# A change to a kernel

A Trainium2 kernel in Tile for eight cores. Each change is traced through the code before it is run; then its result is given, and at the end why.

## The inputs

From the reference program:

~~~python
kernel_name = 'mk_flamingo_gated_d2_seqx_r4_9e6c19'
~~~

The reference program's inputs, by name, type and shape, before any split over the cores:

~~~text
x: bfloat16 [4, 512, 256]
ctx_2048: bfloat16 [4, 512, 512]
g_xattn: bfloat16 [2]
g_ffn: bfloat16 [2]
L0_xattn_w_qkv: bfloat16 [768, 256]
L0_xattn_w_proj: bfloat16 [256, 256]
L0_xattn_b_proj: bfloat16 [256]
L0_ffn_Win: bfloat16 [256, 64]
L0_ffn_bin_: bfloat16 [64]
L0_ffn_W1: bfloat16 [64, 16]
L0_ffn_b1: bfloat16 [64, 16]
L0_ffn_W2: bfloat16 [64, 16]
L0_ffn_b2: bfloat16 [64]
L0_ffn_Wout: bfloat16 [64, 256]
L0_ffn_bout: bfloat16 [256]
L1_xattn_Wq: bfloat16 [256, 1024]
L1_xattn_Wkv: bfloat16 [512, 2048]
L1_xattn_null_kv: bfloat16 [2, 64]
L1_xattn_Wout: bfloat16 [1024, 256]
L1_xattn_ln_scale: bfloat16 [256]
L1_xattn_ln_bias: bfloat16 [256]
L1_ffn_Wg: bfloat16 [256, 8]
L1_ffn_bg: bfloat16 [8]
L1_ffn_W1: bfloat16 [8, 256, 1024]
L1_ffn_W2: bfloat16 [8, 1024, 256]
L1_ffn_W3: bfloat16 [8, 256, 1024]
~~~

## The kernel

This version passes the check below. Parts that the changes do not touch are left out, as marked.

~~~python
from contextlib import ExitStack
import concourse.bass as bass
import concourse.tile as tile
from concourse import mybir, masks
from concourse.dve_ops import TENSOR_MUL_SAT
BF = mybir.dt.bfloat16
F32 = mybir.dt.float32
FH = mybir.dt.float16
I32 = mybir.dt.int32
U32 = mybir.dt.uint32
ACT = mybir.ActivationFunctionType
ALU = mybir.AluOpType
AX = mybir.AxisListType
ET = mybir.EngineType
# ... lines 15 to 21 left out
def input_shard_spec():
    return {"x": (PAIR, None, None), "ctx_2048": (PAIR, None, None)}
def forward(tc, ins, mine, outer, psS, psO, psM, safe):
    nc = tc.nc
    DT = BF if safe else FH
    es = ExitStack()
    cst = es.enter_context(tc.sbuf_pool(name="cst", bufs=1))
    wk = es.enter_context(tc.sbuf_pool(name="wk", bufs=1))
    sm = es.enter_context(tc.sbuf_pool(name="sm", bufs=4))
    att_cm = tc.sbuf_pool(name="att", bufs=1)
    at = att_cm.__enter__()
    early_cm = tc.sbuf_pool(name="early", bufs=1, side="right")
# ... lines 34 to 46 stand in the diff
    half = pid % 2
    xv = ins["x"][0].rearrange("(n t p) d -> n p t d", n=2, p=128)
    xin = cst.tile([128, 4, 256], BF, name="xin")
    ctx = ea.tile([128, 4, 512], BF, name="ctx")
# ... lines 51 to 60 stand in the diff
    zc1 = cst.tile([128, 1], F32, name="zc1")
    dv.memset(zc1[:], 0.0)
    junk = cst.tile([128, 1], F32, name="junk")
    ac.activation(junk[:], zc1[:], ACT.Exp)
    wkv = ea.tile([128, 4, 2048], BF, name="wkv")
    for c0 in (0, 1024, 512, 1536):
        nc.sync.dma_start(out=wkv[:, :, c0:c0 + 512], in_=ins["L1_xattn_Wkv"].rearrange("(c p) f -> p c f", p=128)[:, :, c0:c0 + 512])
    def load(pool, name, shape, src, p0=None):
# ... lines 69 to 82 stand in the diff
    nc.sync.dma_start(out=nkc[0:64, :], in_=ins["L1_xattn_null_kv"][0].unsqueeze(1))
    nc.sync.dma_start(out=nkc[64:128, :], in_=ins["L1_xattn_null_kv"][0].unsqueeze(1))
    nvb = load(cst, "nvb", [16, 64], ins["L1_xattn_null_kv"][1].partition_broadcast(16))
    lns = load(ea, "lns", [128, 256], ins["L1_xattn_ln_scale"].partition_broadcast(128))
    lnb = load(ea, "lnb", [128, 256], ins["L1_xattn_ln_bias"].partition_broadcast(128))
    wg = load(cst, "wg", [128, 2, 8], ins["L1_ffn_Wg"].rearrange("(k p) e -> p k e", p=128))
    bgb = load(cst, "bgb", [128, 8], ins["L1_ffn_bg"].partition_broadcast(128))
    wo1 = load(cst, "wo1", [128, 8, 256], ins["L1_xattn_Wout"].rearrange("(k p) d -> p k d", p=128))
    W1, W3, W2 = [], [], []
    for e in range(8):
        W1.append(load(cst, f"mw1_{e}", [128, 2, 1024], ins["L1_ffn_W1"][e].rearrange("(k p) h -> p k h", p=128)))
        if e < 4:
            W3.append(load(cst, f"mw3_{e}", [128, 2, 1024], ins["L1_ffn_W3"][e].rearrange("(k p) h -> p k h", p=128)))
    vaug = at.tile([128, 8, 16, 32], BF, name="vaug")
    ident = cst.tile([128, 128], BF, name="ident")
# ... lines 98 to 117 stand in the diff
    iof = cst.tile([128, 256], BF, name="iof")
    io8 = cst.tile([128, 8], F32, name="io8")
    ios = cst.tile([128, 2], F32, name="ios")
    onesh = cst.tile([128, 128], FH, name="onesh")
    ltrih = cst.tile([128, 128], FH, name="ltrih")
    rk0 = cst.tile([128, 256], BF, name="rk0")
    rk1 = cst.tile([128, 128], BF, name="rk1")
    def late_consts():
        gp.iota(iof[:], [[1, 256]], base=0, channel_multiplier=0, allow_small_or_imprecise_dtypes=True)
        gp.iota(io8[:], [[1, 8]], base=0, channel_multiplier=0, allow_small_or_imprecise_dtypes=True)
        gp.iota(ios[:], [[256, 2]], base=1, channel_multiplier=2, allow_small_or_imprecise_dtypes=True)
        gp.iota(sel4[:], [[-32, 4]], base=0, channel_multiplier=1, allow_small_or_imprecise_dtypes=True)
        gp.tensor_scalar(sel4[:], sel4[:], 0.0, None, ALU.is_equal)
        gp.tensor_copy(onesh[:], ones[:])
        yield
        gp.affine_select(ltrih[:], onesh[:], [[1, 128]], ALU.is_gt, 0.0, base=0, channel_multiplier=-1)
        gp.tensor_tensor(rk1[:], ltrih[:], ltrih[:], ALU.add)
        gp.tensor_tensor(rk1[:], rk1[:], ident[:], ALU.add)
        yield
        gp.tensor_copy(rk0[:, 0:128], rk1[:])
        gp.tensor_scalar(rk0[:, 128:256], ones[:], 2.0, None, ALU.mult)
        yield
    def stats(src, eps):
        st = sm.tile([128, 6], F32, name="st")
        mv = sm.tile([128, 2], F32, name="mv")
        ve = sm.tile([128, 1], F32, name="ve")
        rs = sm.tile([128, 1], F32, name="rs")
        dv.bn_stats(st[:], src)
        dv.bn_aggr(mv[:], st[:])
# ... lines 147 to 268 stand in the diff
    k1T = at.tile([128, 8, 512], DT, name="k1T")
    v1 = at.tile([128, 4, 16, 65], DT, name="v1")
    nkb = cst.tile([128, 8, 16], BF, name="nkb")
# ... lines 272 to 288 stand in the diff
        gp.memset(nkb[:], 0.0)
        for t in range(8):
            gp.tensor_copy(nkb[0:64, t, 2 * t:2 * t + 1], nkc[0:64, :])
            gp.tensor_copy(nkb[64:128, t, 2 * t + 1:2 * t + 2], nkc[64:128, :])
        nvt = ea.tile([16, 16, 65], BF, name="nvt")
        gp.memset(nvt[:], 1.0)
        yield
        for h in range(16):
            gp.tensor_copy(nvt[:, h, 0:64], nvb[:])
        gp.affine_select(nvx[:], nvt[:], [[1, 16], [0, 65]], ALU.is_equal, 0.0, base=0, channel_multiplier=-1)
        yield
    if safe:
        idf = cst.tile([128, 128], F32, name="idf")
        dv.tensor_copy(idf[:], ident[:])
# ... lines 303 to 306 left out
        selh = cst.tile([128, 16], F32, name="selh")
        dv.tensor_tensor(selh[:], selc[:, 0, 0:16], selc[:, 1, 0:16], ALU.add)
        dv.tensor_tensor(selh[:], selh[:], selc[:, 2, 0:16], ALU.add)
        dv.tensor_tensor(selh[:], selh[:], selc[:, 3, 0:16], ALU.add)
        def neg_max_rows(mx, name):
            mp = cst.tile([128, 4, 32], F32, name="mp")
# ... lines 313 to 319 stand in the diff
            return mT
        def max0(qt):
            mx = cst.tile([128, 16], F32, name="mx0")
            for h in range(16):
                ft, g, eo = h // 8, (h % 8) // 2, h % 2
                S = psS.tile([128, 2, 512], F32, name="Sm", tag="s")
                q = qz[32 * g:32 * g + 32, ft, qt, eo, :]
                mm(S[:, 0, :], q, ctxT[32 * g:32 * g + 32, ft, :], start=True, stop=True)
                mm(S[:, 1, :], q, kT[32 * g:32 * g + 32, ft, :], start=True, stop=True)
# ... lines 329 to 335 stand in the diff
            dv.tensor_copy(nl[:], pn[:, 0:16])
            mx = cst.tile([128, 16], F32, name="mx1")
            for t in range(8):
                for o in range(2):
                    S = psS.tile([128, 2, 512], F32, name="Sm", tag="s")
                    mm(S[:, 0, :], q1[64 * o:64 * o + 64, t, :], k1T[64 * o:64 * o + 64, t, :], start=True, stop=True)
                    dv.tensor_reduce(mx[:, 2 * t + o:2 * t + o + 1], S[:, 0, :], AX.X, ALU.max)
# ... lines 343 to 349 left out
    def keys0(kt, ft):
        return ctxT[:, ft, 128 * kt:128 * kt + 128] if kt < 4 else kT[:, ft, 128 * (kt - 4):128 * (kt - 4) + 128]
    class Tile0:
        def __init__(s, qt, kp, f):
            s.qt, s.kp, s.f = qt, kp, f
        def scores(s):
            ft, g2 = s.f // 2, s.f % 2
            s.S = psS.tile([128, 2, 2, 256], F32, name="S", tag="s")
            for kk in range(2):
                for gi in range(2):
                    g = 2 * g2 + gi
                    mm(s.S[:, gi, kk, :], keys0(2 * s.kp + kk, ft)[32 * g:32 * g + 32, :],
                       qz[32 * g:32 * g + 32, ft, s.qt, :, :], start=True, stop=not safe, skip_group_check=safe)
                    if safe:
                        for eo in range(2):
                            h = 8 * ft + 2 * g + eo
                            mm(s.S[:, gi, kk, 128 * eo:128 * eo + 128], selh[32 * g:32 * g + 32, h:h + 1].to_broadcast([32, 128]),
                               M0[s.qt][32 * g:32 * g + 32, :], start=False, stop=(eo == 1), skip_group_check=True)
        def exp(s):
            s.P = at.tile([128, 2, 2, 2, 128], BF, name="P", tag="P", bufs=3)
            ac.activation(s.P[:].rearrange("p a b c d -> p (a b c d)"), s.S[:].rearrange("p a b c -> p (a b c)"), ACT.Exp, scale=0.25)
        def av(s):
            qt, kp, f = s.qt, s.kp, s.f
            if kp == 0 and f == 0:
                O0[qt] = psO.tile([128, 4, 128], F32, name="O0", tag="o")
                mm(O0[qt][:].rearrange("p a b -> p (a b)"), zrow[:, 0:128], zrow[:, 0:512], start=True, stop=False, skip_group_check=True)
            O = O0[qt]
            for kk in range(2):
                for j in range(4):
                    mm(O[32 * j:32 * j + 32, f, :], vaug[:, 2 * kp + kk, 4 * f + j, :], s.P[:, j // 2, kk, j % 2, :],
                       start=False, stop=(kp == 3 and f == 3 and kk == 1), skip_group_check=True)
            if kp == 3:
                if f == 0:
                    OnL0[qt] = wk.tile([128, 4, 128], FH, name="On", bufs=2)
                zs = wk.tile([128, 128], F32, name="zs", bufs=2)
                dv.stream_shuffle(zs[:], O[:, f, :], SHUF)
                dv.reciprocal(zr0[qt][:, f, :], zs[:])
                dv.tensor_tensor(OnL0[qt][:, f, :], O[:, f, :], zr0[qt][:, f, :], ALU.mult)
    O0 = {}
    O1 = {}
    class Tile1:
        def __init__(s, qt, t):
            s.qt, s.t = qt, t
        def scores(s):
            q1 = q1s[s.qt]
            s.S = psS.tile([128, 2, 4, 128], F32, name="S1", tag="s")
            for kt in range(4):
                for o in range(2):
                    mm(s.S[:, o, kt, :], k1T[64 * o:64 * o + 64, s.t, 128 * kt:128 * kt + 128], q1[64 * o:64 * o + 64, s.t, :],
                       start=True, stop=not safe, skip_group_check=safe)
                    if safe:
                        h = 2 * s.t + o
                        mm(s.S[:, o, kt, :], selh[64 * o:64 * o + 32, h:h + 1].to_broadcast([32, 128]), M1[s.qt][64 * o:64 * o + 32, :],
                           start=False, stop=True, skip_group_check=True)
# ... lines 404 to 410 stand in the diff
                    mm(pn[0:16, 0:128], idf[0:16, 0:16], M1[s.qt][0:16, :], start=False, stop=True, skip_group_check=True)
                pnT[s.qt] = wk.tile([16, 128], BF, name="pnT")
                ac.activation(pnT[s.qt][:], pn[0:16, 0:128], ACT.Exp, scale=0.125)
            s.P = at.tile([128, 2, 4, 128], BF, name="P1", tag="P", bufs=3)
            ac.activation(s.P[:].rearrange("p a b c -> p (a b c)"), s.S[:].rearrange("p a b c -> p (a b c)"), ACT.Exp, scale=0.125)
        def av(s):
            qt = s.qt
            if s.t == 0:
                OnL1[qt] = wk.tile([128, 16, 64], DT, name="On1")
            for o in range(2):
# ... lines 421 to 423 left out
                if h == a:
                    Ot = psO.tile([128, 512], F32, name="O1", tag="o")
                    O1[gi] = Ot
                    mm(Ot[:, 0:65 * (b - a)], pnT[qt][:], nvx[:, a:b, :], start=True, stop=False, skip_group_check=True)
                Ov = O1[gi][:, 0:65 * (b - a)].rearrange("p (h c) -> p h c", c=65)
                for kt in range(4):
                    mm(Ov[:, h - a, :], s.P[:, o, kt, :], v1[:, kt, h, :], start=False, stop=(h == b - 1 and kt == 3), skip_group_check=True)
                if h == b - 1:
# ... lines 432 to 435 left out
                    dv.tensor_tensor(OnL1[qt][:, a:b, :], Ov[:, :, 0:64], zr[:, 0:b - a].unsqueeze(2).to_broadcast([128, b - a, 64]), ALU.mult)
# ... lines 437 to 441 left out
    def out_transposes(qt, gi):
        if gi == 0:
            OTs[qt] = wk.tile([128, 8, 128], DT, name="OT")
        a, b = BATCH[gi]
        Onf = OnL1[qt][:].rearrange("p h d -> p (h d)")
        transpose_to(lambda p: dv.tensor_copy(OTs[qt][:, a:b, :], p), [Onf[:, 128 * k:128 * k + 128] for k in range(a, b)])
# ... lines 448 to 506 stand in the diff
        mm(pp[:, 0:256], OTs[qt][:, 7, :], wo1[:, 7, :], start=False, stop=True)
        mv, rs = stats(pp[:, 0:256], 1e-6)
        a1 = wk.tile([128, 256], F32, name="a1")
        dv.scalar_tensor_tensor(a1[:], pp[:, 0:256], mv[:, 0:1], gsc[:], ALU.subtract, ALU.mult)
        x3 = wk.tile([128, 256], F32, name="x3")
# ... lines 512 to 525 stand in the diff
        dv.tensor_tensor(lg[:], pl[:, 0:8], bgb[:], ALU.add)
        mx = sm.tile([128, 8], F32, name="mx")
        ix = sm.tile([128, 8], U32, name="ix")
        dv.max_with_indices(mx[:], ix[:], lg[:])
        ixf = sm.tile([128, 2], F32, name="ixf")
        dv.tensor_copy(ixf[:], ix[:, 0:2])
        oh1 = sm.tile([128, 8], F32, name="oh1")
        dv.tensor_scalar(oh1[:], io8[:], ixf[:, 0:1], None, ALU.is_equal)
        oh2 = sm.tile([128, 8], F32, name="oh2")
        dv.tensor_scalar(oh2[:], io8[:], ixf[:, 1:2], None, ALU.is_equal)
        M = sm.tile([128, 8], BF, name="M")
        dv.tensor_tensor(M[:], oh1[:], oh2[:], ALU.add)
# ... lines 538 to 540 left out
        ac.activation(th[:], dm[:], ACT.Tanh, scale=0.5)
        yield
        w1 = sm.tile([128, 1], F32, name="w1")
        dv.tensor_scalar(w1[:], th[:], 0.5, 0.5, ALU.mult, ALU.add)
        w2 = sm.tile([128, 1], F32, name="w2")
        dv.tensor_scalar(w2[:], th[:], -0.5, 0.5, ALU.mult, ALU.add)
        w8 = sm.tile([128, 8], F32, name="w8")
        dv.tensor_scalar(w8[:], oh1[:], w1[:], None, ALU.mult)
        dv.scalar_tensor_tensor(w8[:], oh2[:], w2[:], w8[:], ALU.mult, ALU.add)
        dv.scalar_tensor_tensor(x3b[:], X[:], tg[:, 3:4], x3[:], ALU.mult, ALU.add)
        T[qt] = (X, x3b, M, w8)
        yield
    def moe():
        mo = es.enter_context(tc.sbuf_pool(name="mo", bufs=1, reuse_waits="tile"))
        X, x3b, M, w8 = ([T[q][i] for q in range(2)] for i in range(4))
# ... lines 556 to 565 stand in the diff
        cn = sm.tile([1, 16], I32, name="cn")
        cf = sm.tile([1, 8], F32, name="cf")
        dv.tensor_scalar(cn[:, 0:8], pc[0:1, 0:8], 1.0, 256.0, ALU.max, ALU.min)
        dv.tensor_scalar(cf[:], pc[0:1, 0:8], 128.5, 255.0, ALU.is_gt, ALU.mult)
        dv.tensor_scalar(cn[:, 8:16], cf[:], 1.0, None, ALU.add)
        WHY = "clamped to 1..256 on the vector engine"
        def load_counts(ey, o):
            _, v = nc.values_load_multi_w_load_instructions(cn[0:1, o:o + 8], engines=(ey,), min_val=1, max_val=256,
                                                            skip_runtime_bounds_check_because=WHY)
            return v
        def set_shapes(eng, o, dims):
            for i in range(0, 8, 4):
                eng.move_shape([eng.shape_register(o + i + k) for k in range(4)], dims[i:i + 4])
        pos = sm.tile([128, 2, 8], F32, name="pos")
        sw = mo.tile([128, 2, 8, 256], BF, name="sw")
# ... lines 581 to 606 stand in the diff
            for a in range(2):
                dv.tensor_scalar(sTs[e][:, a, :], pp[:, 0:256], ios[:, a:a + 1], None, ALU.is_equal)
        def hidden(e, jg):
            rp, ra, rd1 = pe.shape_register(e), ac.shape_register(e), dv.shape_register(8 + e)
            H = psS.tile([128, 2, 2, 256], F32, name="H", tag="s")
            for a, W in enumerate((W1, W3)):
                for j in range(2):
                    c0 = 128 * (2 * jg + j)
                    for k in range(2):
                        mm(H[:, a, j, :].shape_from_register(rp), W[e][:, k, c0:c0 + 128], xsr[e % 3][:, k, :].shape_from_register(rp),
                           start=(j == 0 and k == 0), stop=(j == 1 and k == 1), skip_group_check=True)
            s1 = mo.tile([128, 2, 256], BF, name="s1", bufs=3)
            g = gts[(4 * e + jg) % 3]
            ac.activation(s1[:].shape_from_register(ra), H[:, 0].shape_from_register(ra), ACT.Silu)
            for j in range(2):
                dv.custom_op(TENSOR_MUL_SAT, out=g[:, j, :].shape_from_register(rd1), in0=s1[:, j, :].shape_from_register(rd1), in1=H[:, 1, j, :].shape_from_register(rd1), s0=BFMAX, s1=-BFMAX)
        def down(e, jg):
            if jg == 0:
                pys[e] = psO.tile([128, 2, 256], F32, name="py", tag="o")
            py, g = pys[e], gts[(4 * e + jg) % 3]
            r2 = pe.shape_register(8 + e)
            for j in range(2):
                w = W2[e][:, 2 * jg + j, :]
                mm(py[:, 0, :], g[:, j, 0:128], w, start=(jg == 0 and j == 0), stop=False, skip_group_check=True)
                mm(py[:, 1, :].shape_from_register(r2), g[:, j, 128:256], w.shape_from_register(r2),
                   start=False, stop=(jg == 3 and j == 1), skip_group_check=True)
            if jg == 3:
                ys[e] = mo.tile([128, 2, 256], BF, name="y", bufs=2)
                ac.copy(ys[e][:, 0, :], py[:, 0, :])
                ra2 = ac.shape_register(8 + e)
                ac.activation(ys[e][:, 1, :].shape_from_register(ra2), py[:, 1, :].shape_from_register(ra2), ACT.Copy)
        def scatter(e):
            r2 = pe.shape_register(8 + e)
            for a in range(2):
                for t in range(2):
                    o, r = po[:, t, :], ys[e][:, a, :]
# ... lines 643 to 652 stand in the diff
                if jg == 0 and e > 0:
                    down(e - 1, 3)
                elif jg > 0:
                    down(e, jg - 1)
                if jg == 1 and e < 7:
                    gather(e + 1)
                if jg == 2:
# ... lines 660 to 664 left out
        for t in range(2):
            dv.scalar_tensor_tensor(mine[:, t, :], po[:, t, :], tg[:, 3:4], x3b[t][:], ALU.mult, ALU.add)
# ... lines 667 to 670 left out
    def drain(g):
        for _ in g:
            pass
    def advance(g, k=1):
        for _ in range(k):
            next(g, None)
    gx, gw, gk, gn, gl = prep_x(), prep_w(), kv1(), nullprep(), late_consts()
    gm = [mid(0), mid(1)]
    gt = [tail(0), tail(1)]
    tiles = [Tile0(q, kp, f) for q in range(2) for kp in range(4) for f in range(4)] + [Tile1(q, t) for q in range(2) for t in range(8)]
    n = len(tiles)
    def open_late():
        early_cm.__exit__(None, None, None)
        la = es.enter_context(tc.sbuf_pool(name="late", bufs=1, side="right", reuse_waits="tile"))
        for e in range(8):
            if e >= 4:
                W3.append(load(la, f"mw3_{e}", [128, 2, 1024], ins["L1_ffn_W3"][e].rearrange("(k p) h -> p k h", p=128)))
            W2.append(load(la, f"mw2_{e}", [128, 8, 256], ins["L1_ffn_W2"][e].rearrange("(k p) d -> p k d", p=128)))
    if safe:
# ... lines 690 to 734 stand in the diff
    drain(gt[0])
# ... lines 736 to 742 stand in the diff
                mm(pz[:, c:c + 4], zr0[q][:, f, :], sel4[:], start=True, stop=True, skip_group_check=True)
        zk = cst.tile([128, 64], F32, name="zk")
        gp_ok = cst.tile([128, 64], F32, name="zok")
        dv.tensor_copy(zall[:, 32:64], pz[:, 0:32])
        gp.tensor_scalar(zk[:, 0:32], zall[:, 0:32], Z_LO, None, ALU.is_ge)
        gp.tensor_scalar(gp_ok[:, 0:32], zall[:, 0:32], Z_HI, None, ALU.is_le)
        gp.tensor_scalar(zk[:, 32:64], zall[:, 32:64], 1.0 / Z_HI, None, ALU.is_ge)
        gp.tensor_scalar(gp_ok[:, 32:64], zall[:, 32:64], 1.0 / Z_LO, None, ALU.is_le)
# ... lines 751 to 757 stand in the diff
    att_cm.__exit__(None, None, None)
    moe()
    es.close()
    return flag
def kernel(tc, ins, outs):
    nc = tc.nc
# ... lines 764 to 770 stand in the diff
            fv = nc.values_load(flag[0:1, 0:1], min_val=0, max_val=1)
            with tc.If(fv == 1):
                forward(tc, ins, mine, outer, psS, psO, psM, True)
        with tc.sbuf_pool(name="fin", bufs=1) as fin:
            every = fin.tile([128, 8, 2, 256], BF, name="every")
            ov = out.rearrange("b (h t p) d -> p (b h) t d", h=2, p=128)
# ... lines 777 to 782 left out
~~~

## The check

Each version is built for the chip and then run in the instruction-level simulator with its race detector on. The run must end, and the outputs must be finite and agree with the reference within bounds. A version can fail by a data race, a semaphore race, a deadlock, NaN or inf, wrong values, a read of memory that it has not written, or a refusal by the build. The simulator fills memory that was never written with NaN and refuses most reads of bytes that still belong to an earlier tile. Tile gives a tile its slot at its first write; tiles of one tag take their slots in the order in which the code first writes them, while other ready work may be reordered; a deadlock over slots is found when the kernel is built. The race detector takes semaphore waits and drains, with what follows from them, as order. Queue order serves between TensorE's matmuls and transposes, except in the row-tile case below; on another engine it does not order a compute instruction's write after an earlier compute instruction's read, whatever the distance. It also counts as data races, when nothing orders them, two engines on one PSUM bank and 32-partition quadrant, reads included; two matmuls from different row tiles of one tiling mode into one bank and quadrant; and two Pool instructions in which different Q7 cores both read or both write the same 16 partitions, the cores being counted from each operand's start partition. A wait on an engine's compute instruction covers its earlier compute instructions. Most reads of SBUF or PSUM bytes last written under another tensor's name are refused, padding included.

## Change 1, to the kernel above

~~~diff
--- before.py
+++ after.py
@@ -34,13 +34,20 @@
     ea = early_cm.__enter__()
     mm = nc.tensor.matmul
     pe, ac, dv, gp = nc.tensor, nc.scalar, nc.vector, nc.gpsimd
-    es.enter_context(tc.manual_schedule(engines={ET.PE, ET.Activation}))
+    es.enter_context(tc.manual_schedule(engines={ET.PE, ET.Activation, ET.DVE, ET.Pool}))
     zw = cst.tile([128, 512], BF, name="zw")
     dv.memset(zw[:], 0.0)
+    split = [False]
+    flip = [0]
+    def mtag(bulk=False):
+        if split[0]:
+            return "m1" if bulk else "m0"
+        flip[0] ^= 1
+        return f"m{flip[0]}"
     def warm(k):
         if safe:
             return
-        pt = psM.tile([128, 512], F32, name="pwarm", tag="m")
+        pt = psM.tile([128, 512], F32, name="pwarm", tag=mtag())
         for _ in range(k):
             mm(pt[:], zw[:, 0:128], zw[:], start=True, stop=True, skip_group_check=True)
     pid = nc.sync.partition_id()
@@ -51,10 +58,14 @@
     wqkv = ea.tile([128, 6, 256], BF, name="wqkv")
     wpr = ea.tile([128, 2, 256], BF, name="wpr")
     gg = cst.tile([128, 4], BF, name="gg")
+    wsrc = ins["L0_xattn_w_qkv"].rearrange("(t p) d -> p t d", p=128)
+    csrc = ins["ctx_2048"][0].rearrange("(t p) d -> p t d", p=128)
     nc.sync.dma_start(out=xin[:, 0:2, :], in_=xv[bass.ds(half, 1)].rearrange("o p t d -> p (o t) d"))
     nc.sync.dma_start(out=xin[:, 2:4, :], in_=xv[bass.ds(1 - half, 1)].rearrange("o p t d -> p (o t) d"))
-    ac.dma_start(out=wqkv[:], in_=ins["L0_xattn_w_qkv"].rearrange("(t p) d -> p t d", p=128))
-    ac.dma_start(out=ctx[:], in_=ins["ctx_2048"][0].rearrange("(t p) d -> p t d", p=128))
+    ac.dma_start(out=wqkv[:, 0:2, :], in_=wsrc[:, 0:2, :])
+    ac.dma_start(out=ctx[:, :, 0:256], in_=csrc[:, :, 0:256])
+    ac.dma_start(out=wqkv[:, 2:6, :], in_=wsrc[:, 2:6, :])
+    ac.dma_start(out=ctx[:, :, 256:512], in_=csrc[:, :, 256:512])
     ac.dma_start(out=gg[:, 0:2], in_=ins["g_xattn"].partition_broadcast(128))
     ac.dma_start(out=gg[:, 2:4], in_=ins["g_ffn"].partition_broadcast(128))
     ac.dma_start(out=wpr[:], in_=ins["L0_xattn_w_proj"].rearrange("(t p) d -> p t d", p=128))
@@ -69,14 +80,14 @@
         t = pool.tile(shape, BF, name=name)
         nc.sync.dma_start(out=t[:], in_=src)
         return t
-    win = load(ea, "win", [128, 2, 64], ins["L0_ffn_Win"].rearrange("(k p) m -> p k m", p=128))
-    w1b = load(ea, "w1b", [64, 1024], ins["L0_ffn_W1"].rearrange("m h -> (m h)").partition_broadcast(64))
-    w2b = load(ea, "w2b", [64, 1024], ins["L0_ffn_W2"].rearrange("m h -> (m h)").partition_broadcast(64))
-    b1r = load(ea, "b1r", [1, 1024], ins["L0_ffn_b1"].rearrange("m h -> (m h)").unsqueeze(0))
-    binc = load(ea, "binc", [64, 1], ins["L0_ffn_bin_"].unsqueeze(1))
-    b2c = load(ea, "b2c", [64, 1], ins["L0_ffn_b2"].unsqueeze(1))
-    wo0 = load(ea, "wo0", [64, 256], ins["L0_ffn_Wout"][:, :])
-    bo0 = load(ea, "bo0", [1, 256], ins["L0_ffn_bout"].unsqueeze(0))
+    win = load(cst, "win", [128, 2, 64], ins["L0_ffn_Win"].rearrange("(k p) m -> p k m", p=128))
+    w1b = load(cst, "w1b", [64, 1024], ins["L0_ffn_W1"].rearrange("m h -> (m h)").partition_broadcast(64))
+    b1c = load(cst, "b1c", [128, 8], ins["L0_ffn_b1"].rearrange("m h -> (m h)").rearrange("(j p) -> p j", p=128))
+    w2c = load(cst, "w2c", [128, 8], ins["L0_ffn_W2"].rearrange("m h -> (m h)").rearrange("(j p) -> p j", p=128))
+    binc = load(cst, "binc", [64, 1], ins["L0_ffn_bin_"].unsqueeze(1))
+    b2c = load(cst, "b2c", [64, 1], ins["L0_ffn_b2"].unsqueeze(1))
+    wo0 = load(cst, "wo0", [64, 256], ins["L0_ffn_Wout"][:, :])
+    bo0 = load(cst, "bo0", [128, 256], ins["L0_ffn_bout"].partition_broadcast(128))
     bpr = load(cst, "bpr", [128, 256], ins["L0_xattn_b_proj"].partition_broadcast(128))
     wq1 = load(cst, "wq1", [128, 2, 1024], ins["L1_xattn_Wq"].rearrange("(k p) f -> p k f", p=128))
     nkc = cst.tile([128, 1], BF, name="nkc")
@@ -98,20 +109,13 @@
     masks.make_identity(nc, ident[:])
     identh = cst.tile([128, 128], FH, name="identh")
     dv.tensor_copy(identh[:], ident[:])
-    ipart = cst.tile([128, 1], I32, name="ipart")
-    gp.iota(ipart[:], [[0, 1]], base=0, channel_multiplier=1)
-    gp.memset(vaug[:, :, :, 16:32], 1.0)
     nhalf = cst.tile([128, 4], F32, name="nhalf")
     dv.memset(nhalf[:], -0.5)
-    emi = cst.tile([128, 1], I32, name="emi")
-    dv.tensor_scalar(emi[:], ipart[:], 16, None, ALU.bitwise_and)
-    emk = cst.tile([128, 2], F32, name="emk")
-    dv.tensor_scalar(emk[:, 0:1], emi[:], 0, None, ALU.is_equal)
-    dv.tensor_scalar(emk[:, 1:2], emi[:], 16, None, ALU.is_equal)
     ones = cst.tile([128, 128], BF, name="ones")
     dv.memset(ones[:], 1.0)
     zrow = cst.tile([1, 512], BF, name="zrow")
     dv.memset(zrow[:], 0.0)
+    gp.memset(vaug[:, 0:4, :, 16:32], 1.0)
     tg = cst.tile([128, 4], F32, name="tg")
     zall = cst.tile([128, 64], F32, name="zall")
     sel4 = cst.tile([128, 4], F32, name="sel4")
@@ -147,122 +151,108 @@
         dv.tensor_scalar(ve[:], mv[:, 1:2], eps, None, ALU.add)
         gp.tensor_tensor(rs[:], ve[:], nhalf[:, 0:1], ALU.pow)
         return mv, rs
-    def layernorm(src, out, eps=1e-5):
-        mv, rs = stats(src, eps)
+    def normalize(src, out, mvrs):
+        mv, rs = mvrs
         dv.tensor_scalar(out, src, mv[:, 0:1], rs[:], ALU.subtract, ALU.mult)
     def transpose_to(dst_fn, srcs):
         dt = srcs[0].dtype
-        pt = psM.tile([128, 8, 128], dt, name="pt", tag="m")
+        pt = psM.tile([128, 8, 128], dt, name="pt", tag=mtag())
         for i, s in enumerate(srcs):
             pe.transpose(pt[:, i, :], s, (identh if dt == FH else ident)[:])
         dst_fn(pt[:, 0:len(srcs), :])
-    wqT = ea.tile([128, 2, 768], BF, name="wqT")
+    wqT = ea.tile([128, 2, 512], BF, name="wqT")
     xn0 = ea.tile([128, 4, 256], FH, name="xn0")
     xnT = ea.tile([128, 2, 512], FH, name="xnT")
     ctxT = at.tile([128, 4, 512], BF, name="ctxT")
     qz = at.tile([128, 2, 2, 2, 128], DT, name="qz")
     kT = at.tile([128, 2, 512], DT, name="kT")
-    def trans_w(k):
-        transpose_to(lambda p: ac.copy(wqT[:, k, :], p.rearrange("p a b -> p (a b)")),
-                     [wqkv[:, t, 128 * k:128 * k + 128] for t in range(6)])
+    wqm = ea.tile([128, 2, 2, 256], BF, name="wqm")
+    dv.memset(wqm[:], 0.0)
+    def trans_wq():
+        pt = psM.tile([128, 8, 128], BF, name="ptq", tag=mtag())
+        for k in range(2):
+            for t in range(2):
+                pe.transpose(pt[:, 2 * k + t, :], wqkv[:, t, 128 * k:128 * k + 128], ident[:])
+        pv = pt[:, 0:4, :].rearrange("p (k t) (g o d) -> p k t g o d", k=2, o=2, d=16)
+        wv = wqm[:].rearrange("p k e (t g o d) -> p k e t g o d", t=2, o=2, d=16)
+        for k in range(2):
+            for eo in range(2):
+                ac.copy(wv[:, k, eo, :, :, eo, :], pv[:, k, :, :, eo, :])
+    def trans_wkv():
+        transpose_to(lambda p: ac.copy(wqT[:], p.rearrange("p (k t) c -> p k (t c)", k=2)),
+                     [wqkv[:, 2 + t, 128 * k:128 * k + 128] for k in range(2) for t in range(4)])
     def trans_ctx(c, eng):
         transpose_to(lambda p: eng(ctxT[:, c:c + 2, :], p.rearrange("p (c t) k -> p c (t k)", c=2)),
                      [ctx[:, t, 128 * (c + i):128 * (c + i) + 128] for i in range(2) for t in range(4)])
     def trans_x(tp):
         transpose_to(lambda p: dv.tensor_copy(xnT[:, :, 256 * tp:256 * tp + 256], p.rearrange("p (k t) q -> p k (t q)", k=2)),
                      [xn0[:, 2 * tp + t, 128 * k:128 * k + 128] for k in range(2) for t in range(2)])
-    def q_proj(ft):
-        pq = psM.tile([128, 512], F32, name="pq", tag="m")
-        for k in range(2):
-            mm(pq[:, 0:256], wqT[:, k, 128 * ft:128 * ft + 128], xnT[:, k, 0:256], start=(k == 0), stop=(k == 1))
-        for eo in range(2):
-            dv.tensor_scalar(qz[:, ft, :, eo, :], pq[:, 0:256].rearrange("p (t q) -> p t q", t=2), emk[:, eo:eo + 1], None, ALU.mult)
+    def q_proj(qt):
+        for ft in range(2):
+            pq = psM.tile([128, 2, 128], F32, name="pq", tag=mtag())
+            for eo in range(2):
+                for k in range(2):
+                    mm(pq[:, eo, :], wqm[:, k, eo, 128 * ft:128 * ft + 128], xnT[:, k, 128 * qt:128 * qt + 128], start=(k == 0), stop=(k == 1))
+            dv.tensor_copy(qz[:, ft, qt, :, :], pq[:])
     warm(9)
-    trans_w(0)
-    trans_w(1)
-    warm(3)
+    trans_wq()
+    warm(2)
+    sts = [stats(xin[:, t, :], 1e-5) for t in range(2)]
     for t in range(2):
-        layernorm(xin[:, t, :], xn0[:, t, :])
+        normalize(xin[:, t, :], xn0[:, t, :], sts[t])
+    gp.tensor_copy(vaug[:, 0:4, :, 0:16], ctx[:, :, 256:512].rearrange("p t (h d) -> p t h d", d=16))
     trans_ctx(0, ac.copy)
     trans_x(0)
-    warm(2)
     q_proj(0)
-    q_proj(1)
-    warm(2)
+    trans_wkv()
     ac.activation(tg[:], gg[:], ACT.Tanh)
-    gp.tensor_copy(vaug[:, 0:4, :, 0:16], ctx[:, :, 256:512].rearrange("p t (h d) -> p t h d", d=16))
     wpP = cst.tile([128, 4, 256], BF, name="wpP")
     xb0 = cst.tile([128, 2, 256], BF, name="xb0")
     gsc = cst.tile([128, 256], F32, name="gsc")
     gbi = cst.tile([128, 256], F32, name="gbi")
     def prep_x():
+        q_proj(1)
+        sts = [stats(xin[:, t, :], 1e-5) for t in range(2, 4)]
+        gp.memset(vaug[:, 4:8, :, 16:32], 1.0)
+        yield
         for t in range(2, 4):
-            layernorm(xin[:, t, :], xn0[:, t, :])
-            yield
+            normalize(xin[:, t, :], xn0[:, t, :], sts[t - 2])
+        yield
         trans_x(1)
         yield
         for ft in range(2):
-            pk = psM.tile([128, 512], F32, name="pk", tag="m")
+            pk = psM.tile([128, 512], F32, name="pk", tag=mtag())
             for k in range(2):
-                mm(pk[:], wqT[:, k, 256 + 128 * ft:256 + 128 * ft + 128], xnT[:, k, :], start=(k == 0), stop=(k == 1))
+                mm(pk[:], wqT[:, k, 128 * ft:128 * ft + 128], xnT[:, k, :], start=(k == 0), stop=(k == 1))
             dv.tensor_copy(kT[:, ft, :], pk[:])
             yield
         for tp in range(2):
-            pv = psM.tile([128, 2, 256], F32, name="pv", tag="m")
+            pv = psM.tile([128, 2, 256], F32, name="pv", tag=mtag())
             for t in range(2):
                 for k in range(2):
-                    mm(pv[:, t, :], xnT[:, k, 256 * tp + 128 * t:256 * tp + 128 * t + 128], wqT[:, k, 512:768], start=(k == 0), stop=(k == 1))
+                    mm(pv[:, t, :], xnT[:, k, 256 * tp + 128 * t:256 * tp + 128 * t + 128], wqT[:, k, 256:512], start=(k == 0), stop=(k == 1))
             dv.tensor_copy(vaug[:, 4 + 2 * tp:6 + 2 * tp, :, 0:16], pv[:].rearrange("p t (h d) -> p t h d", d=16))
             yield
-    w1k = ea.tile([64, 1024], BF, name="w1k")
-    w2k = ea.tile([64, 1024], BF, name="w2k")
-    winT = ea.tile([64, 2, 128], BF, name="winT")
-    winE = cst.tile([128, 2, 1024], DT, name="winE")
-    w2o = cst.tile([128, 8, 256], DT, name="w2o")
-    bz = cst.tile([128, 8], F32, name="bz")
+    w1k = cst.tile([64, 1024], BF, name="w1k")
+    w2s = cst.tile([128, 8, 64], BF, name="w2s")
     bo = cst.tile([128, 256], F32, name="bo")
     def prep_w():
-        trans_ctx(2, dv.tensor_copy)
-        yield
         wprP = ea.tile([128, 2, 16, 32], BF, name="wprP")
         gp.memset(wprP[:], 0.0)
         gp.tensor_copy(wprP[:, :, :, 0:16], wpr[:].rearrange("p t (h d) -> p t h d", d=16))
+        yield
+        yield
+        transpose_to(lambda p: dv.tensor_copy(wpP[:], p.rearrange("p (f t) c -> p f (t c)", f=4)),
+                     [wprP[:, t, 4 * f:4 * f + 4, :].rearrange("p j d -> p (j d)") for f in range(4) for t in range(2)])
         gp.affine_select(w1k[:], w1b[:], [[1, 64], [0, 16]], ALU.is_equal, 0.0, base=0, channel_multiplier=-1)
-        gp.affine_select(w2k[:], w2b[:], [[1, 64], [0, 16]], ALU.is_equal, 0.0, base=0, channel_multiplier=-1)
         yield
         for t in range(2):
             dv.scalar_tensor_tensor(xb0[:, t, :], bpr[:], tg[:, 0:1], xin[:, t, :], ALU.mult, ALU.add)
-        yield
-        transpose_to(lambda p: dv.tensor_copy(wpP[:], p.rearrange("p (f t) c -> p f (t c)", f=4)),
-                     [wprP[:, t, 4 * f:4 * f + 4, :].rearrange("p j d -> p (j d)") for f in range(4) for t in range(2)])
-        yield
-        ptw = psM.tile([128, 8, 128], BF, name="ptw", tag="m")
-        for k in range(2):
-            pe.transpose(ptw[0:64, k, :], win[:, k, :], ident[:])
-        dv.tensor_copy(winT[:], ptw[0:64, 0:2, :])
-        yield
-        for k in range(2):
-            for j in range(2):
-                pw = psM.tile([128, 512], F32, name="pw", tag="m")
-                mm(pw[:], winT[:, k, :], w1k[:, 512 * j:512 * j + 512], start=True, stop=True)
-                dv.tensor_copy(winE[:, k, 512 * j:512 * j + 512], pw[:])
-                yield
-        for j in range(4):
-            pw = psM.tile([128, 512], F32, name="pw", tag="m")
-            for i in range(2):
-                mm(pw[:, 256 * i:256 * i + 256], w2k[:, 128 * (2 * j + i):128 * (2 * j + i) + 128], wo0[:], start=True, stop=True)
-            dv.tensor_copy(w2o[:, 2 * j:2 * j + 2, :], pw[:].rearrange("p (a b) -> p a b", a=2))
-            yield
-        pb = psM.tile([128, 512], F32, name="pb", tag="m")
-        for j in range(8):
-            mm(pb[:, j:j + 1], w1k[:, 128 * j:128 * j + 128], binc[:], start=True, stop=False, skip_group_check=True)
-            mm(pb[:, j:j + 1], b1r[:, 128 * j:128 * j + 128], ones[0:1, 0:1], start=False, stop=True, skip_group_check=True)
-        dv.tensor_copy(bz[:], pb[:, 0:8])
-        yield
-        pb2 = psM.tile([128, 512], F32, name="pb2", tag="m")
-        mm(pb2[:, 0:256], b2c[:].to_broadcast([64, 128]), wo0[:], start=True, stop=False)
-        mm(pb2[:, 0:256], ones[0:1, :], bo0[:], start=False, stop=True)
-        dv.tensor_scalar(bo[:], pb2[:, 0:256], tg[:, 2:3], None, ALU.mult)
+        w2t = ea.tile([128, 8, 64], BF, name="w2t")
+        gp.affine_select(w2t[:], w2c[:].unsqueeze(2).to_broadcast([128, 8, 64]), [[128, 8], [-16, 64]], ALU.is_ge, 0.0, base=0, channel_multiplier=1)
+        gp.affine_select(w2s[:], w2t[:], [[-128, 8], [16, 64]], ALU.is_ge, 0.0, base=15, channel_multiplier=-1)
+        yield
+        dv.tensor_scalar(bo[:], bo0[:], tg[:, 2:3], None, ALU.mult)
         gp.tensor_scalar(gsc[:], lns[:], tg[:, 1:2], None, ALU.mult)
         gp.tensor_scalar(gbi[:], lnb[:], tg[:, 1:2], None, ALU.mult)
         yield
@@ -272,17 +262,23 @@
     nvx = cst.tile([16, 16, 65], BF, name="nvx")
     def kv1():
         gp.memset(v1[:, :, :, 64:65], 1.0)
+        trans_ctx(2, dv.tensor_copy)
+        yield
         for b in range(2):
             for t in range(4 * b, 4 * b + 4):
-                pk = psM.tile([128, 512], F32, name="pk", tag="m")
+                pk = psM.tile([128, 512], F32, name="pk", tag=mtag(True))
                 for c in range(4):
                     mm(pk[:], wkv[:, c, 128 * t:128 * t + 128], ctxT[:, c, :], start=(c == 0), stop=(c == 3))
+                    if c == 1:
+                        yield
                 dv.tensor_copy(k1T[:, t, :], pk[:])
                 yield
             for kt in range(4):
-                pk = psM.tile([128, 512], F32, name="pk", tag="m")
+                pk = psM.tile([128, 512], F32, name="pk", tag=mtag(True))
                 for c in range(4):
                     mm(pk[:], ctxT[:, c, 128 * kt:128 * kt + 128], wkv[:, c, 1024 + 512 * b:1024 + 512 * b + 512], start=(c == 0), stop=(c == 3))
+                    if c == 1:
+                        yield
                 dv.tensor_copy(v1[:, kt, 8 * b:8 * b + 8, 0:64], pk[:].rearrange("p (h d) -> p h d", d=64))
                 yield
     def nullprep():
@@ -313,7 +309,7 @@
             dv.memset(mp[:], 0.0)
             for g in range(4):
                 dv.tensor_scalar(mp[:, g, 0:16], mx, -1.0, None, ALU.mult)
-            pm = psM.tile([128, 512], F32, name="pm", tag="m")
+            pm = psM.tile([128, 512], F32, name="pm", tag=mtag())
             mm(pm[:, 0:128], mp[:].rearrange("p a b -> p (a b)"), idf[:], start=True, stop=True)
             mT = cst.tile([128, 128], F32, name=name)
             dv.tensor_copy(mT[:], pm[:, 0:128])
@@ -329,7 +325,7 @@
                 dv.tensor_reduce(mx[:, h:h + 1], S[:].rearrange("p a b -> p (a b)"), AX.X, ALU.max)
             return neg_max_rows(mx[:], f"m0_{qt}")
         def max1(qt, q1):
-            pn = psM.tile([128, 512], F32, name="pnm", tag="m")
+            pn = psM.tile([128, 512], F32, name="pnm", tag=mtag())
             for t in range(8):
                 mm(pn[:, 0:16], q1[:, t, :], nkb[:, t, :], start=(t == 0), stop=(t == 7))
             nl = cst.tile([128, 16], F32, name="nl")
@@ -404,7 +400,7 @@
         def exp(s):
             if s.t == 0:
                 q1 = q1s[s.qt]
-                pn = psM.tile([128, 512], F32, name="pn", tag="m")
+                pn = psM.tile([128, 512], F32, name="pn", tag=mtag())
                 for t in range(8):
                     mm(pn[0:16, 0:128], nkb[:, t, :], q1[:, t, :], start=(t == 0), stop=(t == 7 and not safe), skip_group_check=safe)
                 if safe:
@@ -448,59 +444,71 @@
     x2bs = {}
     def mid(qt):
         On = OnL0[qt]
-        pp = psM.tile([128, 512], F32, name="pp", tag="m")
+        pp = psM.tile([128, 512], F32, name="pp", tag=mtag())
         for f in range(4):
             mm(pp[:, 0:256], On[:, f, :], wpP[:, f, :], start=(f == 0), stop=(f == 3))
         x1 = wk.tile([128, 256], F32, name="x1")
         dv.scalar_tensor_tensor(x1[:], pp[:, 0:256], tg[:, 0:1], xb0[:, qt, :], ALU.mult, ALU.add)
-        xn = wk.tile([128, 256], FH, name="xn")
-        layernorm(x1[:], xn[:])
+        sts = stats(x1[:], 1e-5)
         x1b = wk.tile([128, 256], F32, name="x1b")
         gp.tensor_tensor(x1b[:], x1[:], bo[:], ALU.add)
         yield
-        yield
+        xn = wk.tile([128, 256], FH, name="xn")
+        normalize(x1[:], xn[:], sts)
         yield
         xT = wk.tile([128, 2, 128], FH, name="xT")
         transpose_to(lambda p: dv.tensor_copy(xT[:], p), [xn[:, 0:128], xn[:, 128:256]])
         yield
+        ps = psM.tile([128, 512], F32, name="ps", tag=mtag())
+        for k in range(2):
+            mm(ps[0:64, 0:128], win[:, k, :], xT[:, k, :], start=(k == 0), stop=(k == 1))
+        sT = wk.tile([64, 128], DT, name="sTf")
+        dv.tensor_scalar(sT[:], ps[0:64, 0:128], binc[:], None, ALU.add)
+        yield
         hT = wk.tile([128, 8, 128], DT, name="hT")
         for jg in range(2):
-            ph = psM.tile([128, 4, 128], F32, name="ph", tag="m")
+            ph = psM.tile([128, 4, 128], F32, name="ph", tag=mtag())
             for j in range(4):
-                for k in range(2):
-                    mm(ph[:, j, :], winE[:, k, 128 * (4 * jg + j):128 * (4 * jg + j) + 128], xT[:, k, :], start=(k == 0), stop=(k == 1))
+                mm(ph[:, j, :], w1k[:, 128 * (4 * jg + j):128 * (4 * jg + j) + 128], sT[:], start=True, stop=True)
             for j in range(4):
-                dv.tensor_scalar(hT[:, 4 * jg + j, :], ph[:, j, :], bz[:, 4 * jg + j:4 * jg + j + 1], 0.0, ALU.add, ALU.max)
+                dv.tensor_scalar(hT[:, 4 * jg + j, :], ph[:, j, :], b1c[:, 4 * jg + j:4 * jg + j + 1], 0.0, ALU.add, ALU.max)
             yield
-        po = psM.tile([128, 512], F32, name="po", tag="m")
+        pg = psM.tile([128, 512], F32, name="pgf", tag=mtag())
         for j in range(8):
-            mm(po[:, 0:256], hT[:, j, :], w2o[:, j, :], start=(j == 0), stop=(j == 7))
+            mm(pg[0:64, 0:128], w2s[:, j, :], hT[:, j, :], start=(j == 0), stop=(j == 7))
+        gT = wk.tile([64, 128], DT, name="gT")
+        dv.tensor_scalar(gT[:], pg[0:64, 0:128], b2c[:], None, ALU.add)
+        yield
+        po = psM.tile([128, 512], F32, name="po", tag=mtag())
+        mm(po[:, 0:256], gT[:], wo0[:], start=True, stop=True)
         x2 = wk.tile([128, 256], F32, name="x2")
         dv.scalar_tensor_tensor(x2[:], po[:, 0:256], tg[:, 2:3], x1b[:], ALU.mult, ALU.add)
-        xn2 = wk.tile([128, 256], FH, name="xn2")
-        layernorm(x2[:], xn2[:])
+        sts = stats(x2[:], 1e-5)
         x2bs[qt] = wk.tile([128, 256], F32, name="x2b", bufs=2)
         gp.tensor_tensor(x2bs[qt][:], x2[:], gbi[:], ALU.add)
         yield
-        yield
+        xn2 = wk.tile([128, 256], FH, name="xn2")
+        normalize(x2[:], xn2[:], sts)
         yield
         xT2 = wk.tile([128, 2, 128], FH, name="xT2")
         transpose_to(lambda p: dv.tensor_copy(xT2[:], p), [xn2[:, 0:128], xn2[:, 128:256]])
         yield
         q1 = wk.tile([128, 8, 128], DT, name="q1", bufs=2)
         for t4 in range(2):
-            pq = psM.tile([128, 4, 128], F32, name="pq1", tag="m")
+            pq = psM.tile([128, 4, 128], F32, name="pq1", tag=mtag())
             for t in range(4):
                 for k in range(2):
                     mm(pq[:, t, :], wq1[:, k, 128 * (4 * t4 + t):128 * (4 * t4 + t) + 128], xT2[:, k, :], start=(k == 0), stop=(k == 1))
             dv.tensor_copy(q1[:, 4 * t4:4 * t4 + 4, :], pq[:])
-            yield
+            if t4 == 0:
+                yield
         q1s[qt] = q1
         if safe:
             M1[qt] = max1(qt, q1)
+        yield
     T = {}
     def tail(qt):
-        pp = psM.tile([128, 512], F32, name="pp1", tag="m")
+        pp = psM.tile([128, 512], F32, name="pp1", tag=mtag())
         for k in range(7):
             mm(pp[:, 0:256], OTs[qt][:, k, :], wo1[:, k, :], start=(k == 0), stop=False)
         out_transposes(qt, 2)
@@ -512,14 +520,13 @@
         dv.scalar_tensor_tensor(x3[:], a1[:], rs[:], x2bs[qt][:], ALU.mult, ALU.add)
         yield
         X = wk.tile([128, 256], FH, name="X", bufs=2)
-        layernorm(x3[:], X[:])
-        yield
+        normalize(x3[:], X[:], stats(x3[:], 1e-5))
         yield
         XT = wk.tile([128, 2, 128], FH, name="XT")
         transpose_to(lambda p: dv.tensor_copy(XT[:], p), [X[:, 0:128], X[:, 128:256]])
         x3b = wk.tile([128, 256], F32, name="x3b", bufs=2)
         yield
-        pl = psM.tile([128, 512], F32, name="pl", tag="m")
+        pl = psM.tile([128, 512], F32, name="pl", tag=mtag())
         for k in range(2):
             mm(pl[:, 0:8], XT[:, k, :], wg[:, k, :], start=(k == 0), stop=(k == 1))
         lg = sm.tile([128, 8], F32, name="lg")
@@ -556,10 +563,10 @@
         gts = [mo.tile([128, 2, 256], BF, name=f"g{i}") for i in range(3)]
         for t in gts:
             gp.memset(t[:], 0.0)
-        pc = psM.tile([128, 512], F32, name="pc", tag="m")
+        pc = psM.tile([128, 512], F32, name="pc", tag=mtag())
         for t in range(2):
             mm(pc[0:1, 0:8], ones[:, 0:1], M[t][:], start=(t == 0), stop=(t == 1))
-        pr = psM.tile([128, 512], F32, name="pr", tag="m")
+        pr = psM.tile([128, 512], F32, name="pr", tag=mtag())
         mm(pr[:, 0:8], ltrih[:], M[0][:], start=True, stop=True, skip_group_check=True)
         mm(pr[:, 8:16], ltrih[:], M[1][:], start=True, stop=False, skip_group_check=True)
         mm(pr[:, 8:16], ones[:], M[0][:], start=False, stop=True, skip_group_check=True)
@@ -581,26 +588,27 @@
         for t in range(2):
             dv.scalar_tensor_tensor(pos[:, t, :], pr[:, 8 * t:8 * t + 8], 1.0, M[t][:], ALU.add, ALU.mult)
             dv.tensor_scalar(pos[:, t, :], pos[:, t, :], -1.0, None, ALU.add)
-        for e in range(8):
+        def gather_matrix(e):
             for t in range(2):
-                (dv if e < 2 else gp).tensor_scalar(sw[:, t, e, :], iof[:], pos[:, t, e:e + 1], w8[t][:, e:e + 1], ALU.is_equal, ALU.mult)
+                dv.tensor_scalar(sw[:, t, e, :], iof[:], pos[:, t, e:e + 1], w8[t][:, e:e + 1], ALU.is_equal, ALU.mult)
+        gather_matrix(0)
         set_shapes(pe, 0, [[(1, v)] for v in load_counts(ET.PE, 0)])
         set_shapes(ac, 0, [[(1, v), (256, 2)] for v in load_counts(ET.Activation, 0)])
         set_shapes(dv, 8, [[(1, v)] for v in load_counts(ET.DVE, 0)])
-        po = psM.tile([128, 2, 256], F32, name="pout", tag="m")
+        po = psM.tile([128, 2, 256], F32, name="pout", tag=mtag())
         mm(po[:].rearrange("p a b -> p (a b)"), zrow[:, 0:128], zrow[:, 0:512], start=True, stop=False, skip_group_check=True)
         xsr = [mo.tile([128, 2, 256], BF, name=f"xs{i}") for i in range(3)]
         pys, ys, sTs, Hs = {}, {}, {}, {}
         def gather(e):
             rp, ra = pe.shape_register(e), ac.shape_register(e)
-            pg = psM.tile([128, 2, 256], F32, name="pg", tag="m")
+            pg = psM.tile([128, 2, 256], F32, name="pg", tag=mtag())
             for k in range(2):
                 for t in range(2):
                     mm(pg[:, k, :].shape_from_register(rp), X[t][:, 128 * k:128 * k + 128], sw[:, t, e, :].shape_from_register(rp),
                        start=(k == 0 and t == 0), stop=(k == 1 and t == 1), skip_group_check=True)
             ac.activation(xsr[e % 3][:].shape_from_register(ra), pg[:].shape_from_register(ra), ACT.Copy)
         def scatter_matrix(e):
-            pp = psM.tile([128, 512], F32, name="pcode", tag="m")
+            pp = psM.tile([128, 512], F32, name="pcode", tag=mtag())
             mm(pp[:, 0:256], M[0][:, e:e + 1].to_broadcast([128, 128]), rk0[:], start=True, stop=False, skip_group_check=True)
             mm(pp[:, 128:256], M[1][:, e:e + 1].to_broadcast([128, 128]), rk1[:], start=False, stop=True, skip_group_check=True)
             sTs[e] = mo.tile([128, 2, 256], BF, name="sT", bufs=3)
@@ -643,10 +651,13 @@
                     if a == 1:
                         o, r = (v.shape_from_register(r2) for v in (o, r))
                     mm(o, sTs[e][:, a, 128 * t:128 * t + 128], r, start=False, stop=(e == 7 and a == 1 and t == 1), skip_group_check=True)
+        gather_matrix(1)
         gather(0)
         for e in range(8):
             for jg in range(4):
                 hidden(e, jg)
+                if jg == 1 and e < 6:
+                    gather_matrix(e + 2)
                 if e == 0 and jg == 0:
                     set_shapes(pe, 8, [[(1, v)] for v in load_counts(ET.PE, 8)])
                     set_shapes(ac, 8, [[(1, v)] for v in load_counts(ET.Activation, 8)])
@@ -690,45 +701,47 @@
         drain(gx)
         M0[0] = max0(0)
         M0[1] = max0(1)
+    split[0] = True
+    chain = [gx, gw, gm[0], gm[1], gt[0]]
+    starts = {0: gx, 7: gw, 17: gm[0], 32: gm[1], 40: gt[0]}
+    cur = [gx]
     tiles[0].scores()
     tiles[1].scores()
     for i in range(n):
         step[0] = i
+        cur[0] = starts.get(i, cur[0])
+        if i == 32:
+            split[0] = False
         tiles[i].exp()
         need = {8: gx, 32: gm[0], 40: gm[1]}.get(i + 2)
+        fast = i >= 32
         if need is not None:
             tiles[i].av()
             drain(need)
-            if i + 2 == 40:
-                pass
             tiles[i + 2].scores()
+            if fast:
+                advance(cur[0])
         else:
             if i + 2 < n:
                 tiles[i + 2].scores()
+            if fast:
+                advance(cur[0])
             tiles[i].av()
         for d in [d for d in due if d[0] <= i]:
             due.remove(d)
             d[1]()
-        if i < 6:
-            advance(gx, 2)
-        if 1 <= i < 16:
-            advance(gw)
+        advance(cur[0])
+        if i > 4:
             advance(gl)
-        if i >= 6:
             advance(gn)
-        if 5 <= i < 30 and (i % 3 or i > 16):
-            advance(gk)
-        if i == 29:
+        if 1 <= i < 32:
+            advance(gk, 2 if i % 8 == 7 else 1)
+        if i == 30:
             drain(gw)
             drain(gn)
+        if i == 31:
             drain(gk)
             open_late()
-        if 16 <= i < 30:
-            advance(gm[0], 1)
-        if 32 <= i < 38 :
-            advance(gm[1], 2)
-        if i >= 40 and i < 47:
-            advance(gt[0], 1)
     for d in due:
         d[1]()
     ac.activation(junk[:], zc1[:], ACT.Silu)
@@ -736,7 +749,7 @@
     drain(gt[1])
     flag = None
     if not safe:
-        pz = psM.tile([128, 512], F32, name="pz", tag="m")
+        pz = psM.tile([128, 512], F32, name="pz", tag=mtag())
         for q in range(2):
             for f in range(4):
                 c = 16 * q + 4 * f
@@ -751,7 +764,7 @@
         gp.tensor_tensor(zk[:], zk[:], gp_ok[:], ALU.mult)
         zm = cst.tile([128, 1], BF, name="zm")
         dv.tensor_reduce(zm[:], zk[:], AX.X, ALU.min)
-        pf = psM.tile([128, 512], F32, name="pf", tag="m")
+        pf = psM.tile([128, 512], F32, name="pf", tag=mtag())
         mm(pf[0:1, 0:1], zm[:], ones[:, 0:1], start=True, stop=True)
         flag = outer.tile([1, 1], I32, name="flag")
         dv.tensor_scalar(flag[:], pf[0:1, 0:1], 1e9 if FORCE else 127.5, None, ALU.is_lt)
@@ -764,7 +777,7 @@
     ins = {k: v[tuple([slice(None)] * len(v.shape))] for k, v in ins.items()}
     out = outs[0][:, :, :]
     with (tc.sbuf_pool(name="outer", bufs=1) as outer, tc.psum_pool(name="psS", bufs=2) as psS,
-          tc.psum_pool(name="psO", bufs=2) as psO, tc.psum_pool(name="psM", bufs=2) as psM):
+          tc.psum_pool(name="psO", bufs=2) as psO, tc.psum_pool(name="psM", bufs=1) as psM):
         mine = outer.tile([128, 2, 256], BF, name="mine")
         flag = forward(tc, ins, mine, outer, psS, psO, psM, False)
         if SAFE:
~~~

### Trace

1. Inventory, in diff order.
- `manual_schedule` gains `ET.DVE` and `ET.Pool`; `mtag` picks "m0" or "m1" from `split` and `flip`; every psM tile takes its tag from it.
- The `wqkv` and `ctx` loads are split in two each.
- The FFN constants move to `cst`; `b1c`, `w2c` and a broadcast `bo0` replace `b1r`, `w2b` and the one-row `bo0`.
- `ipart`, `emi` and `emk` go; the `vaug` memset is halved, and its second half moves into `prep_x`.
- `layernorm` becomes `stats` plus `normalize`; `wqm`, `trans_wq` and `trans_wkv` replace `trans_w`; `q_proj` goes per `qt`.
- `prep_w` loses `winE`, `w2o` and `bz` and gains `w2s`; `kv1` yields in mid-accumulation.
- `mid` runs the factored FFN through `sT`, `hT` and `gT`; `tail` loses a yield.
- `moe` gains `gather_matrix`, and its psM tiles use `mtag()`.
- The main loop drives one chain through `starts` and `cur`; psM goes from `bufs=2` to `bufs=1`.

2. PSUM space. psS holds 2 slots of 2 banks (`[128, 2, 512]` F32 is 4 KiB), which is 4 banks. psO holds 2. psM was one tag with 2 slots and is now two tags with 1 slot each, again 2 banks. The total of 8 fits. What changed is which slot a tile may use: before, either free slot of "m"; now only the one of its tag.

3. SBUF. `winE` (4096 bytes), `w2o` (4096) and `bz` leave `cst`. `win` (256), `w1b` (2048), `w1k` (2048), `w2s` (1024), `wo0` (512), `bo0` (512) and some small columns enter. `cst` shrinks. The early pool trades `wqT` columns and the FFN tiles for `wqm` (2048) and `w2t` (1024). No growth needs a sum.

4. `trans_wq`: is the view legal, and is `wqm` fully written? `pv` is p, k=2, t=2, g=4, o=2, d=16, from `pt[:, 0:4, :]`. `wv` is p, k, e, t, g, o, d, where 256 = 2·4·2·16. Each `ac.copy` has the shape p, t, g, d on both sides. `dv.memset(wqm[:], 0.0)` writes the remaining columns under the same name. The two eo groups in `q_proj` run one after the other in a bank, each opened and finished before the next, so clearing bits under `start` loses no partial sum. Closed.

5. `w2s`: the first select keeps p + 128j − 16m >= 0, the second 15 − p − 128j + 16m >= 0, so m = (128j+p)//16. That matches the hidden order of `w1k`, whose columns are (m, 16). `b1c` and `w2c` use h = 128j + p. `sT` adds `binc`, `hT` adds `b1c` with the relu, `gT` adds `b2c`, and `bo` carries only the output bias. The algebra agrees with the folded form.

6. `kv1` holds `pk` across the new yields. Can another tile of its tag come in between? During the split phase `mtag(True)` gives "m1" and only `kv1` passes True; everything else takes "m0". `kv1` starts advancing at i = 1, after `split[0] = True`, and `drain(gk)` runs at i = 31. `split[0] = False` runs at i = 32. No other "m1" tile comes between the halves. Closed by `if i == 31:` followed by `drain(gk)`.

7. Does any "m0" tile stay open across a yield in the chain? `pk`, `pv`, `ps`, `ph`, `pgf`, `po` and `pq1` are each read in the same step that writes them. The max-rows tile in safe mode comes after the read of `pnm`. Closed.

8. Chain order. `gx` is drained at i = 6 (i + 2 = 8). `gw` starts at 7 and has ten trips through i = 16, more than its yields. `gm[0]` starts at 17, after `OnL0[0]` is finished by tile 15, and is drained at i = 30. `gm[1]` starts at 32, after tile 31's `av`, and is drained at 38. `sts` held across one yield uses `sm`, with `bufs=4`, and only one chain generator runs at a time. No problem appears.

9. From i = 32, `flip` alternates. `tail` opens `pp1`, and `out_transposes(qt, 2)` opens one more psM tile before `pp` is closed by `mm(pp[:, 0:256], OTs[qt][:, 7, :], ...)`. Two successive calls give opposite tags, so the nested tile goes into the other slot. The matmuls and reads of `pp` end before the next yield. That closes only because exactly one tile is nested.

10. `moe`: the same question for a tile that lives long. `split[0]` stays False: the only assignments are `split[0] = True` before the loop and `split[0] = False` at i == 32. Call the tag that `pc` gets A and the other B.
- `pc` → A; read by the `cn` and `cf` instructions.
- `pr` → B; read by the `pos` instructions.
- `po` ("pout") → A. Its first write is the `zrow` matmul, which waits only for the earlier reads of `pc`.
- `gather(0)`: `pg` → B, after the reads of `pr`.
- The next call, whether `scatter_matrix(0)` or `gather(1)`, → A.

The call site of `scatter_matrix` is in left-out lines, but `if jg == 1 and e < 7:` / `gather(e + 1)` is printed, so a next call exists either way.

11. Can A's single slot be free then? `po` is written by `scatter(e)` up to `stop=(e == 7 and a == 1 and t == 1)`, and is read only after the e loop by `dv.scalar_tensor_tensor(mine[:, t, :], po[:, t, :], ...)`. So its slot is released after those reads. The next A tile must be first written before that: `scatter_matrix(e)` produces `sTs[e]`, which `scatter(e)` reads, and `gather(1)` produces `xsr[1]`, which `hidden(1, ...)` reads. PE is in code order as well, so the blocked matmul stands ahead of every later scatter matmul. The release of `po` needs those scatters, they need the blocked matmul, and it needs the release of `po`. The cycle depends on no timing. With the earlier `bufs=2` on tag "m", `po` occupied one slot and the rest took turns in the other.

12. Remaining places. `gather_matrix` moves to DVE with `sw` written per expert: 0 and 1 before `gather(0)`, e + 2 at jg 1. `gather(e+1)` then always finds its `sw`. The halved `vaug` memsets cover rows 0:4 and 4:8 before use. Neither adds an earlier fault.

13. Weighing: everything outside `moe` appears sound. The slot cycle around `pout` arises on every schedule, and slot deadlocks are found while the kernel is built, before any simulated value or race could count. The forecast is a deadlock over tag A of psM, at the second psM tile after `pout`.

Verdict before the run: it deadlocks (chance of passing: 3 in 100).

### Result

The version deadlocked.

~~~text
concourse.bass_interp.DeadlockException: Deadlock detected!
Tile pg_2066 (needed by I-2067, InstMatmult from kernel.py::607) is waiting for a slot of tag 'm1' of pool 'psM' (bufs=1); all of that tag's slots are held by pout_1974.
If the tiles on a line above must be live at the same time, raise bufs= for their tag or give some of them another tag.
Core 0, ins I-2068, InstMatmult from kernel.py::607 deadlocked waiting for instruction I-2067, InstMatmult from kernel.py::607 to start in instruction I-2068
Core 0, ins I-2069, InstMatmult from kernel.py::607 deadlocked waiting for instruction I-2068, InstMatmult from kernel.py::607 to start in instruction I-2069
Core 0, ins I-2071, InstActivation from kernel.py::609 deadlocked waiting for instruction I-2068, InstMatmult from kernel.py::607 to complete in instruction I-2071
Core 0, ins I-2071, InstActivation from kernel.py::609 deadlocked waiting for instruction I-2070, InstMatmult from kernel.py::607 to complete in instruction I-2071
Core 0, ins I-2073, InstMatmult from kernel.py::624 deadlocked waiting for instruction I-2070, InstMatmult from kernel.py::607 to start in instruction I-2073
Core 0, ins I-2074, InstMatmult from kernel.py::624 deadlocked waiting for instruction I-2073, InstMatmult from kernel.py::624 to start in instruction I-2074
Core 0, ins I-2075, InstMatmult from kernel.py::624 deadlocked waiting for instruction I-2074, InstMatmult from kernel.py::624 to start in instruction I-2075
Core 0, ins I-2076, InstMatmult from kernel.py::624 deadlocked waiting for instruction I-2075, InstMatmult from /opt
~~~

## Trying a fix

Steps 10 and 11 found this fault. Tag A is the message's 'm1': pout_1974 holds its only slot, and pg_2066, in gather, waits through I-2067 at line 607. Lines 609 and 624 queue behind it; the message is cut after that. A fixed tag for pout is needed.

~~~diff
--- before.py
+++ after.py
@@ -596,5 +596,6 @@
         set_shapes(ac, 0, [[(1, v), (256, 2)] for v in load_counts(ET.Activation, 0)])
         set_shapes(dv, 8, [[(1, v)] for v in load_counts(ET.DVE, 0)])
-        po = psM.tile([128, 2, 256], F32, name="pout", tag=mtag())
+        split[0] = True
+        po = psM.tile([128, 2, 256], F32, name="pout", tag=mtag(True))
         mm(po[:].rearrange("p a b -> p (a b)"), zrow[:, 0:128], zrow[:, 0:512], start=True, stop=False, skip_group_check=True)
         xsr = [mo.tile([128, 2, 256], BF, name=f"xs{i}") for i in range(3)]
~~~

pout now keeps m1 and every later pg and pcode takes m0, each released by its own copy or compare before the next. pc and pr are read earlier in code, so pout gets its slot. The total stays 8 banks, with the single rotating slot the old kernel had. The remaining risk is a hidden value or order fault, chiefly tail(0) being advanced at i = 40 before the due list, whose delays are left out. Chance of passing: 77 in 100.

The patched version read memory that it had not written, or went out of bounds.

~~~text
concourse.bass_interp.WorkerFailure: Worker process crashed during simulation: 1 (exit code 1), 2 (exit code 1), 3 (exit code 1), 4 (exit code 1), 5 (exit code 1), 6 (exit code 1), 7 (exit code 1), 8 (exit code 1)
Worker 1 raised RuntimeError: Attempt to read data for sbuf tensor OT_1459 (id: 203) accessed memory that's uninitialized
(The other workers' errors are in this exception's `raised`, and on stderr.)
~~~

### A second try, on top of the first

The first fault is gone: no slot is reported missing, and the run reaches the simulator, where a read it had hidden shows. OT_1459 is an OT tile, likely that of query tile 0. starts gives gt[0] at i = 40, and fast = i >= 32 then advances it before av and before the due loop. The first step of tail(0) reads OTs[0] blocks 0 to 6 for pp. Those blocks are filled by out_transposes callbacks run from due; their delays are left out, so likely the second batch, due by i = 40, is still pending when the matmuls are emitted. Before the change, tail(0) first advanced at i = 40 after that loop. A repair must restore that order; skipping only the early advance at 40 does so and keeps the second advance for every other trip.

~~~diff
--- before.py
+++ after.py
@@ -716,5 +716,5 @@
         tiles[i].exp()
         need = {8: gx, 32: gm[0], 40: gm[1]}.get(i + 2)
-        fast = i >= 32
+        fast = i >= 32 and i != 40
         if need is not None:
             tiles[i].av()
~~~

At i = 40 gt[0] now starts only at advance(cur[0]) behind the due loop, as in the passing kernel, so blocks 0 to 6 are written before tail(0) reads them. One step moves later and tail(0) still finishes in the loop, ahead of drain(gt[0]). gm[1] has its early advances and is drained at 38. No tile or slot is added. What remains is a different unwritten read or a race that this one hid. Chance of passing: 82 in 100.

The patched version passed the check.

The run confirms the two edits together: no deadlock and no unwritten read. It does not prove the first edit alone beyond the build, and nothing ran on a chip. The patch cures both faults. It gives up one early step of `gt[0]`, at i = 40, and in `moe` the alternation of the tags from `pout` on; the rest of the change stays. That a batch was still pending in `due` was a guess at left-out lines, which the pass supports but does not show.

## Why change 1 failed

The first rule comes from the code and the build's message: a tag with one slot serves no second tile until the last read of the first, so a tile that lives through the expert loop needs a tag that nothing in that loop uses, or a tag with a further slot for the others. Before the change the second slot of "m" gave the other tiles that room.

The second rule comes from the simulator: for most reads, the part of a tile that is read must be written by instructions that the code emits before its reader. When a reader is emitted ahead of the writer, Tile has no earlier write to wait for, and the read finds memory that this tile has not written. `tail(0)` reads blocks 0 to 6 of `OTs[0]`, and the callbacks in `due` likely fill them; the lines that put callbacks into `due` are not printed, and the message names neither the reading instruction nor the blocks. In the earlier kernel `advance(gt[0], 1)` stood behind the `due` loop, under `if i >= 40 and i < 47:`. The change kept the start at 40 but put one `advance(cur[0])` in front of that loop. The delays in `due` are left out, so the pending callback at 40 is likely, not shown.

On a chip. The build stops while the instructions are being ordered, so no program exists and nothing reaches a chip.

The trace in hindsight. The forecast was right by the right cause for the first failure. Steps 10 and 11 decided it and hold: the alternation returns to the tag of `pout` while that tile is still needed. Step 10 could not see the call of `scatter_matrix`, which is in left-out lines, and covered both cases; the message names `pg`, which likely settles `gather(1)` as the first tile there.

Step 8 checked when `gw`, `gm[0]` and `gm[1]` start and when `gx` is drained, but not when `tail(0)` starts, at `40: gt[0]`. Its "No problem appears" and the statement in step 13 that everything outside `moe` appears sound did not stand: the run of the first try read an `OT` tile that was not written. The patched version, which leaves out the early advance at 40, passed.

To carry over. When one tag with two slots becomes two alternating tags with one slot each, list the tiles that stay live across two or more later allocations. Check by hand that no later tile which must be written before their last use falls on the same tag. When a generator gains an earlier call in a loop, check its first trip against every callback that must have run by then.
